# A change to a kernel

A Trainium2 kernel in raw Bass. Each change is traced through the code before it is run; then its result is given, and at the end why.

## The inputs

From the reference program:

~~~python
kernel_name = 'mk_conv_attn_hybrid_d2_conv_nhwc128_r4_65f8a1'
~~~

The reference program's inputs, by name, type and shape:

~~~text
x: float32 [8, 16, 16, 32]
L0_conv_w_in: float32 [32, 32]
L0_conv_b_in: float32 [32]
L0_conv_dw_w: float32 [3, 3, 1, 32]
L0_conv_dw_b: float32 [32]
L0_conv_ln_g: float32 [32]
L0_conv_ln_b: float32 [32]
L0_conv_w_off: float32 [32, 144]
L0_conv_b_off: float32 [144]
L0_conv_w_msk: float32 [32, 72]
L0_conv_b_msk: float32 [72]
L0_conv_w_out: float32 [32, 32]
L0_conv_b_out: float32 [32]
L1_ffn_router_w: float32 [32, 8]
L1_ffn_router_b: float32 [8]
L1_ffn_expert_w: float32 [8, 32, 32]
L1_ffn_expert_b: float32 [8, 32]
~~~

## The kernel

This version passes the check below. Parts that the changes do not touch are left out, as marked.

~~~python
from contextlib import ExitStack
import concourse.bass as bass
from concourse import mybir
F32 = mybir.dt.float32
I32 = mybir.dt.int32
ALU = mybir.AluOpType
ACT = mybir.ActivationFunctionType
AX = mybir.AxisListType.X
NI, H, W, C = 8, 16, 16, 32
P = NI * H
G, GC = 8, 4
K = 3
NP = K * K
NOFF, NMSK = 2 * NP * G, NP * G
NPROJ = NOFF + NMSK
PAD = 2 * NI
D = K
TW = 2 * K - 1
CHUNKS = ((0, 4), (4, 8), (12, 4))
MAXG = 8 * G
HALVES = 2
GA = 2
GI = NI // GA
GT = GI * HALVES
NT = NI * HALVES
NE = 8
GN_EPS, CONV_EPS, LN_EPS = 1e-5, 1e-6, 1e-5
SCORE_BOUND = float(C)
MAGIC = 1597463007.0
OUT_OF_RACE = -1e30
WARM = (12, 12, 8, 4, 16, 6, 24)
def bcast(ap, dim, n):
    shape = list(ap.shape)
    return ap.unsqueeze(dim).to_broadcast(shape[:dim] + [n] + shape[dim:])
def window(x0, nx):
    spans = [(s, max(0, -s - x0), min(nx, W - s - x0)) for s in range(1 - K, K)]
    return sorted(spans, key=lambda t: (t[2] - t[1] != nx, t[0]))
def hybrid_block(nc, a, out):
    with ExitStack() as ctx:
        def sb(name, shape, dt=F32):
            return ctx.enter_context(nc.sbuf_tensor(name, shape, dt))
        def sem(name):
            return ctx.enter_context(nc.semaphore(name))
# ... lines 44 to 50 left out
        expert4 = sb("expert4", [P, NE, C])
# ... lines 52 to 56 left out
        ident = wide_ident[:, PAD:PAD + P]
# ... lines 58 to 62 left out
        neg_bound = sb("neg_bound", [P, 1])
# ... lines 64 to 80 left out
        expert_b_bd = sb("expert_b_bd", [GT * NE, GT, C])
# ... lines 82 to 127 left out
        tok_c = sb("tok_c", [P, NT, C])
        tok_q = sb("tok_q", [P, NT, C])
        tok_v = sb("tok_v", [P, NT])
        tok_d = sb("tok_d", [P, NT])
        tok_r = sb("tok_r", [P, NT])
        tok_ln = sb("tok_ln", [P, NT, C])
        values = sb("values", [P, NT, C + 1])
        lnT = sb("lnT", [P, GA, HALVES, P])
        probs = image_all[:, 0:H // 2, :].rearrange("p y j -> p (y j)").rearrange(
            "p (n h s) -> p n h s", n=NI, h=HALVES)
        att_r = sb("att_r", [P, NT])
        att = sb("att", [P, NT, C])
        tok2 = sb("tok2", [P, NT, C])
        tok2_ln = sb("tok2_ln", [P, NT, C])
        ln2T = sb("ln2T", [P, GA, HALVES, P])
        logit = sb("logit", [P, NT, NE])
        lsame = sb("lsame", [P, NT, NE])
        first = sb("first", [P, NT, NE])
        second = sb("second", [P, NT, NE])
        l_rest = sb("l_rest", [P, NT, NE])
        top = sb("top", [P, 9, NT])
        gate = sb("gate", [P, NT, NE])
        gateT = sb("gateT", [GT * NE, GA, P])
        gated = sb("gated", [P, GT, NE, C])
        moe = sb("moe", [P, NT, C])
        result = sb("result", [P, NT, C])
        nw = sb("nw", [P, 2, GT])
        ps = ctx.enter_context(nc.psum_tensor("ps", [P, 8, 512], F32))
        image_dram = nc.dram_tensor("image_dram", [P, W * C], F32).ap()
        x_in, vec_in, w_in_in, b_in_in, proj_in, tok_in, late_in, img_stored, img_spread, stored = (
            sem(n) for n in ("x_in", "vec_in", "w_in_in", "b_in_in", "proj_in", "tok_in", "late_in",
                             "img_stored", "img_spread", "stored"))
        pool_step, step, table_step = sem("pool_step"), sem("step"), sem("table_step")
        consts, w_in_ready, proj_w_ready, x_tok_ready, late_ready, values_ready = (
            sem(n) for n in ("consts", "w_in_ready", "proj_w_ready", "x_tok_ready", "late_ready",
                             "values_ready"))
        (vec_T, x_mean, x_var, xT_done, conv_done, x_proj_done, conv_T, proj_done, images_done, flag_sum,
         taps_used, sampT_done, conv_out, lnT_done, scores_done, pv_done, ln2T_done, logits_done,
         gateT_done, bias_done, experts_done) = (
            sem(n) for n in ("vec_T", "x_mean", "x_var", "xT_done", "conv_done", "x_proj_done", "conv_T",
                             "proj_done", "images_done", "flag_sum", "taps_used", "sampT_done", "conv_out",
                             "lnT_done", "scores_done", "pv_done", "ln2T_done", "logits_done", "gateT_done",
                             "bias_done", "experts_done"))
        (x_squared, gn_std_ready, conv_squared, conv_std_ready, x_proj_ready, gT_ready, probs_ready, abs_ready,
         hats_ready, over_ready, sampT_ready, tok_squared, tok_std_ready, lnT_ready, exp_done, ln2T_ready,
         tok2_squared, tok2_std_ready, gap_exp, gateT_ready) = (
            sem(n) for n in ("x_squared", "gn_std_ready", "conv_squared", "conv_std_ready", "x_proj_ready",
                             "gT_ready", "probs_ready", "abs_ready", "hats_ready", "over_ready", "sampT_ready",
                             "tok_squared", "tok_std_ready", "lnT_ready", "exp_done", "ln2T_ready",
                             "tok2_squared", "tok2_std_ready", "gap_exp", "gateT_ready"))
        (seg_ready, conv_w_ready, x_summed, x_centred, x_sqsummed, x_normed, xnT_ready, conv_summed, conv_normed,
         logits_read, over_added, flag_ready, taps_ready, samp_ready, tok_centred, tok_summed, tok_normed,
         tok2_centred, tok2_summed, tok2_normed, gap_ready, gate_ready, experts_read, result_ready) = (
            sem(n) for n in ("seg_ready", "conv_w_ready", "x_summed", "x_centred", "x_sqsummed", "x_normed",
                             "xnT_ready", "conv_summed", "conv_normed", "logits_read", "over_added",
# ... lines 183 to 186 left out
        def pbank(b, n=512, at=0):
            return ps[:, b, at:at + n]
        proj_ps = ps[:, :, :].rearrange("p b (t j) -> p (b t) j", t=2)
        CHUNK_SLOT = (12, 4, 0)
        IMG0 = 3
        ACC = (2, 0, 1)
        CONV_OUT = PV = 3
        SCORE = (5, 6)
        EXPERT = ((7, 0), (5, 6, 7, 0))
        ROW_OF = (0, 1, 2, 5, 8)
        def part(buf, ch, per, pattern, **sizes):
            x0, nx = CHUNKS[ch]
            return buf[:, per * x0 * G:per * (x0 + nx) * G].rearrange(pattern, **sizes)
        def hat_of(ch):
            return part(hat, ch, 2 * NP * D, "p (s d j) -> p s d j", s=2 * NP, d=D)
        def tokens_of(t, ga, h, q2):
            return t.rearrange("n y (b q) c -> q (y b) n c", q=4)[2 * h + q2, :, ga * GI:(ga + 1) * GI, :]
        def expert_bank(ga, i):
            return EXPERT[ga][i % len(EXPERT[ga])]
        @block.sync
        def _(sp):
            sp.dma_start(x_rows[:, :], a["x"].rearrange("n y x c -> y n (x c)")).then_inc(x_in, 16)
            sp.dma_start(vec_rows[0:NP, :, :], bcast(a["dw_w"].rearrange("y x o c -> (y x o) c"), 1, 4)).then_inc(vec_in, 16)
            sp.dma_start(w_in4[:, :], a["w_in"].unsqueeze(0).to_broadcast([4, C, C])).then_inc(w_in_in, 16)
            sp.dma_start(proj_raw[0:96, 0:NOFF], a["w_off"].unsqueeze(0).to_broadcast([3, C, NOFF])).then_inc(proj_in, 16)
            sp.dma_start(proj_raw[0:96, NOFF:NPROJ], a["w_msk"].unsqueeze(0).to_broadcast([3, C, NMSK])).then_inc(proj_in, 16)
            sp.dma_start(proj_raw[96:97, 0:NOFF], a["b_off"].unsqueeze(0)).then_inc(proj_in, 16)
            sp.dma_start(proj_raw[96:97, NOFF:NPROJ], a["b_msk"].unsqueeze(0)).then_inc(proj_in, 16)
            sp.dma_start(b_out_all[:, :], a["b_out"].unsqueeze(0).to_broadcast([P, C])).then_inc(tok_in, 16)
            for ga in range(GA):
                for h in range(HALVES):
                    for q2 in range(2):
                        sp.dma_start(x_tok[64 * q2:64 * q2 + 64, ga, h, :, :],
                                     tokens_of(a["x"], ga, h, q2)).then_inc(tok_in, 16)
            for q in range(4):
                sp.dma_start(expert4[q * C:(q + 1) * C, :, :],
                             a["expert_w"].rearrange("e d c -> d e c")).then_inc(late_in, 16)
            sp.dma_start(expert_b8[:, :], a["expert_b"].unsqueeze(0).to_broadcast([GT, NE, C])).then_inc(late_in, 16)
            sp.dma_start(router4[:, :], a["router_w"].unsqueeze(0).to_broadcast([4, C, NE])).then_inc(late_in, 16)
            sp.dma_start(w_out4[:, :], a["w_out"].unsqueeze(0).to_broadcast([4, C, C])).then_inc(late_in, 16)
            sp.dma_start(router_b_all[:, :], a["router_b"].unsqueeze(0).to_broadcast([P, NE])).then_inc(late_in, 16)
            sp.wait_ge(flag_ready, 1)
            far = sp.value_load(flag[0:1, 0:1], min_val=0, max_val=1)
            with sp.If(far > 0):
                sp.wait_ge(x_proj_ready, 1)
                sp.dma_start(image_dram, x_proj[:, :]).then_inc(img_stored, 16)
                sp.wait_ge(img_stored, 16)
                for n in range(NI):
                    sp.dma_start(image_all[n:P:NI, :, :],
                                 image_dram[n:P:NI, :].unsqueeze(0).to_broadcast([H, H, W * C])
                                 ).then_inc(img_spread, 16)
            for ga in range(GA):
                sp.wait_ge(result_ready, ga + 1)
                for q2 in range(2):
                    sp.dma_start(tokens_of(out, ga, 0, q2),
                                 result[64 * q2:64 * q2 + 64, ga * GT:ga * GT + GI, :]).then_inc(stored, 16)
            sp.wait_ge(stored, GA * 4 * 16)
        @block.gpsimd
        def _(g):
            count = [0]
            def then(ins):
                count[0] += 1
                ins.then_inc(pool_step, 1)
                g.wait_ge(pool_step, count[0])
            def where(view, pattern, base, mult, op, fill):
                return g.affine_select(out=view, in_=view, compare_op=op, fill=fill, base=base,
                                       pattern=pattern, channel_multiplier=mult)
            then(g.memset(wide_ident[:, :], 0.0))
            where(wide_ident[:, :], [[-1, P + 2 * PAD]], PAD, 1, ALU.not_equal, 1.0).then_inc(consts, 1)
            g.memset(eps[:, 0:1], GN_EPS)
            g.memset(eps[:, 1:2], CONV_EPS)
            g.memset(neg_bound[:, :], -SCORE_BOUND)
            g.memset(minus_one[:, :], -1.0)
            g.memset(ones[:, :], 1.0)
            g.memset(conv_w[:, :, :, :], 0.0).then_inc(consts, 1)
            g.memset(xnT[:, :, :, :], 0.0).then_inc(consts, 1)
            then(g.memset(quad_mask[:, :], 1.0))
            then(where(quad_mask[:, :], [[-32, 4]], 0, 1, ALU.is_ge, 0.0))
            then(where(quad_mask[:, :], [[32, 4]], 31, -1, ALU.is_ge, 0.0))
            g.wait_ge(w_in_in, 16)
            g.tensor_tensor(w_in_bd[:, :, :], bcast(w_in4[:, :], 1, 4), bcast(quad_mask[:, :], 2, C),
                            ALU.mult).then_inc(w_in_ready, 1)
            then(g.memset(gT[:, 5, :], 0.0))
            g.memset(gT[96:97, :, :], 1.0).then_inc(consts, 1)
            g.wait_ge(consts, 4)
            then(g.tensor_tensor(proj_mask[:, :], quad_mask[0:97, 0:3],
                                 quad_mask[0:97, 3:4].to_broadcast([97, 3]), ALU.add))
            g.wait_ge(proj_in, 4 * 16)
            for q in range(3):
# ... lines 276 to 278 left out
                ins = g.tensor_scalar(proj_w[:, q, NOFF:NPROJ].rearrange("p (s g) -> p s g", g=G),
                                      proj_raw[:, NOFF:NPROJ].rearrange("p (g s) -> p s g", g=G),
                                      proj_mask[:, q:q + 1], None, ALU.mult)
            ins.then_inc(proj_w_ready, 1)
            g.wait_ge(tok_in, 9 * 16)
            xt = x_tok[:, :, :, :, :].rearrange("p a h n c -> p (a h n) c")
            g.tensor_tensor(xt, xt, bcast(b_out_all[:, :], 1, NT), ALU.add).then_inc(x_tok_ready, 1)
            g.wait_ge(late_in, 8 * 16)
            g.tensor_tensor(w_out_bd[:, :, :], bcast(w_out4[:, :], 1, 4), bcast(quad_mask[:, :], 2, C),
                            ALU.mult).then_inc(late_ready, 1)
            g.tensor_tensor(router_bd[:, :, :], bcast(router4[:, :], 1, 4), bcast(quad_mask[:, :], 2, NE),
                            ALU.mult).then_inc(late_ready, 1)
            then(g.memset(tile_mask[:, :], 1.0))
            then(where(tile_mask[:, :], [[-NE, GT]], 0, 1, ALU.is_ge, 0.0))
            then(where(tile_mask[:, :], [[NE, GT]], NE - 1, -1, ALU.is_ge, 0.0))
            g.tensor_tensor(expert_b_bd[:, :, :], bcast(expert_b8[:, :], 1, GT),
                            bcast(tile_mask[:, :], 2, C), ALU.mult).then_inc(late_ready, 1)
            g.memset(values[:, :, C:C + 1], 1.0)
            g.iota(priority[:, :], [[-1, NE]], base=NE, channel_multiplier=0,
                   allow_small_or_imprecise_dtypes=True)
            for x0, nx in CHUNKS:
                g.iota(coord_x[:, NP * x0:NP * (x0 + nx)].rearrange("p (i j x) -> p i j x", i=K, j=K),
                       [[1, K], [0, K], [1, nx]], base=x0 - 1, channel_multiplier=0,
                       allow_small_or_imprecise_dtypes=True)
            g.iota(coord_ky[:, :], [[0, K], [1, K]], base=-1, channel_multiplier=0,
                   allow_small_or_imprecise_dtypes=True)
            g.iota(part_no[:, :], [[0, 1]], base=0, channel_multiplier=1)
            g.iota(pixel_no[:, :], [[1, W]], base=0, channel_multiplier=0,
                   allow_small_or_imprecise_dtypes=True).then_inc(late_ready, 1)
            for ga in range(GA):
                g.wait_ge(tok_normed, ga + 1)
                g.tensor_copy(values[:, ga * GT:(ga + 1) * GT, 0:C],
                              tok_ln[:, ga * GT:(ga + 1) * GT, :]).then_inc(values_ready, 1)
        @block.tensor
        def _(pe):
            def keep_warm(bank, n):
                for _ in range(n):
                    pe.matmul(pbank(bank, P), ident, ident, start=True, stop=True)
            pe.wait_ge(consts, 1)
            keep_warm(7, WARM[0])
            pe.wait_ge(seg_ready, 1)
            pe.wait_ge(x_summed, 1)
            pe.matmul(pbank(0, C), seg_mean[:, :], x_sum[:, :], start=True, stop=True).then_inc(x_mean, 1)
            pe.wait_ge(vec_in, 4 * 16)
            pe.transpose(pbank(1, 12), vec_rows[:, :, :].rearrange("r q c -> r (q c)"),
                         ident[0:12, 0:12]).then_inc(vec_T, 1)
            keep_warm(7, WARM[1])
            pe.wait_ge(x_sqsummed, 1)
            pe.matmul(pbank(0, C), seg_mean[:, :], x_sqsum[:, :], start=True, stop=True).then_inc(x_var, 1)
            keep_warm(7, WARM[2])
            pe.wait_ge(b_in_in, 16)
            pe.wait_ge(consts, 2)
            pe.matmul(pbank(3), ones[0:1, :], bcast(b_in_row[:, :], 1, W), start=True, stop=False,
                      skip_group_check=True)
# ... lines 333 to 348 left out
            ins.then_inc(conv_done, 1)
            pe.wait_ge(w_in_ready, 1)
            for b in range(4):
                ins = pe.matmul(pbank(3, P, b * P), xnT[:, b, 1:1 + H, :], w_in_bd[:, :, :],
# ... lines 353 to 379 left out
            for ch, (x0, nx) in enumerate(CHUNKS):
# ... lines 381 to 385 left out
                for ty in range(TW):
# ... lines 387 to 389 left out
                    for j, (s, lo, hi) in enumerate(window(x0, nx)):
                        ins = pe.matmul(pbank(ACC[ch], (hi - lo) * C, lo * C), ident,
                                        view[:, s + K - 1, lo * C:hi * C],
                                        start=(ty == 0 and j == 0), stop=(ty == TW - 1 and j == TW - 1),
                                        skip_group_check=True)
                    ins.then_inc(taps_used, 1)
            pe.wait_ge(samp_ready, 1)
            for b in range(4):
                ins = pe.transpose(pbank(7, P, b * P), samp[:, b * P:(b + 1) * P], ident)
            ins.then_inc(sampT_done, 1)
            pe.wait_ge(late_ready, 1)
            for ga in range(GA):
                pe.wait_ge(sampT_ready, ga + 1)
                for h in range(HALVES):
                    for q2 in range(2):
                        for n in range(GI):
                            ins = pe.matmul(ps[64 * q2:64 * q2 + 64, CONV_OUT + ga, (h * GI + n) * C:(h * GI + n + 1) * C],
                                            sampT[:, ga * GI + n, :, :], w_out_bd[:, 2 * h + q2, :],
                                            start=True, stop=True)
                ins.then_inc(conv_out, 1)
            keep_warm(7, WARM[6])
            def channels_first(bank, src, ga):
                for h in range(HALVES):
                    i = ga * GT + h * GI
                    t = pe.transpose(pbank(bank, P, h * P), src[:, i:i + GI, :], ident)
                return t
            def scores(n):
                ga, q = n // GI, n % GI
                if n >= 2:
                    pe.wait_ge(exp_done, n - 1)
                for h in range(HALVES):
                    ins = pe.matmul(pbank(SCORE[n % 2], 2 * P, h * 2 * P), lnT[q * C:(q + 1) * C, ga, h, :],
                                    lnT[q * C:(q + 1) * C, ga, :, :], start=True, stop=True)
                ins.then_inc(scores_done, 1)
            def weighted(n):
                ga, q = n // GI, n % GI
                pe.wait_ge(exp_done, n + 1)
                for s in range(HALVES):
                    for h in range(HALVES):
                        ins = pe.matmul(pbank(PV + ga, C + 1, (s * GI + q) * (C + 1)), probs[:, n, h, s * P:(s + 1) * P],
                                        values[:, ga * GT + h * GI + q, :], start=(h == 0), stop=(h == HALVES - 1))
                ins.then_inc(pv_done, 1)
            def router(ga):
                pe.wait_ge(ln2T_ready, ga + 1)
                pe.wait_ge(late_ready, 4)
                for h in range(HALVES):
                    ins = pe.matmul(pbank(1, GI * NE, h * GI * NE), ln2T[:, ga, h, :], router_bd[:, :, :],
                                    start=True, stop=True)
                ins.then_inc(logits_done, 1)
            def expert_bias(ga):
                pe.wait_ge(gate_ready, ga + 1)
                pe.transpose(ps[0:GT * NE, 1, P:2 * P], gate[:, ga * GT:(ga + 1) * GT, :], ident).then_inc(gateT_done, 1)
                pe.wait_ge(gateT_ready, ga + 1)
                pe.matmul(pbank(1, GT * C, 2 * P), gateT[:, ga, :], expert_b_bd[:, :, :], start=True,
                          stop=True).then_inc(bias_done, 1)
            def experts(ga, tiles):
                for i in tiles:
                    h, q = i // GI, i % GI
                    turn = len(EXPERT[ga])
                    if i >= turn:
                        pe.wait_ge(experts_read, ga * GT + i - turn + 1)
                    pe.matmul(pbank(expert_bank(ga, i), NE * C), ln2T[q * C:(q + 1) * C, ga, h, :],
                              expert4[q * C:(q + 1) * C, :, :], start=True, stop=True).then_inc(experts_done, 1)
            for ga in range(GA):
                pe.wait_ge(tok_normed, ga + 1)
                channels_first(2 - ga, tok_ln, ga).then_inc(lnT_done, 1)
                pe.wait_ge(lnT_ready, ga + 1)
                scores(ga * GI)
                scores(ga * GI + 1)
                pe.wait_ge(values_ready, ga + 1)
                weighted(ga * GI)
                scores(ga * GI + 2)
                weighted(ga * GI + 1)
                scores(ga * GI + 3)
                weighted(ga * GI + 2)
                if ga == 1:
                    pe.wait_ge(tok2_normed, 1)
                    channels_first(2, tok2_ln, 0).then_inc(ln2T_done, 1)
                weighted(ga * GI + 3)
            router(0)
            experts(0, range(2))
            expert_bias(0)
            experts(0, range(2, GT))
            pe.wait_ge(tok2_normed, 2)
            channels_first(2, tok2_ln, 1).then_inc(ln2T_done, 1)
            router(1)
            experts(1, range(4))
            expert_bias(1)
            experts(1, range(4, GT))
        @block.scalar
        def _(act):
            def load_table(func, done):
                act.activation(table[:, :], ones[0:1, 0:1], func).then_inc(table_step, 1)
                act.wait_ge(table_step, done)
            for i, name in enumerate(("dw_b", "ln_g", "ln_b")):
                act.dma_start(vec_rows[NP + i:NP + i + 1, :, :],
                              a[name].unsqueeze(0).unsqueeze(0).to_broadcast([1, 4, C])).then_inc(vec_in, 16)
            act.dma_start(b_in_row[:, :], a["b_in"].unsqueeze(0)).then_inc(b_in_in, 16)
            act.wait_ge(consts, 2)
            load_table(ACT.Sqrt, 1)
            act.wait_ge(x_centred, 1)
            act.activation(x_sq[:, :], x_cent[:, :], ACT.Square).then_inc(x_squared, 1)
            act.wait_ge(x_var, 1)
            act.activation(gn_std[:, :], pbank(0, C), ACT.Sqrt, bias=eps[:, 0:1]).then_inc(gn_std_ready, 1)
            act.wait_ge(conv_done, 1)
            act.activation(c_sq[:, :], pbank(2), ACT.Square).then_inc(conv_squared, 1)
            act.wait_ge(conv_summed, 1)
            act.activation(c_std[:, :], c_sum[:, :], ACT.Sqrt, bias=eps[:, 1:2], scale=1.0 / C).then_inc(conv_std_ready, 1)
            load_table(ACT.Gelu, 2)
            act.wait_ge(x_proj_done, 1)
            act.activation(x_proj[:, :], pbank(3), ACT.Copy).then_inc(x_proj_ready, 1)
            act.wait_ge(consts, 4)
            act.wait_ge(conv_w_ready, 1)
            for lo, hi, n in ((0, 2, 96), (2, 5, 96), (5, 6, 32)):
# ... lines 504 to 510 left out
            for ch, (x0, nx) in enumerate(CHUNKS):
# ... lines 512 to 517 left out
                p = part(prob, ch, NP, "p (s j) -> p (s j)", s=NP)
                act.activation(p, p, ACT.Exp).then_inc(probs_ready, 1)
                if ch > 0:
                    act.wait_ge(over_ready, ch)
                act.activation(ab.rearrange("p s (x g) -> p x s g", g=G), off, ACT.Abs).then_inc(abs_ready, 1)
                act.activation(by_x[:, 0], off, ACT.Relu, scale=-1.0)
                act.activation(by_x[:, 2], off, ACT.Relu)
                act.wait_ge(abs_ready, ch + 1)
                act.activation(here[:, :, 1, :], ab, ACT.Copy, bias=1.0, scale=-1.0).then_inc(hats_ready, 1)
                act.activation(over[:, 0:2 * NP * nx * G], absoff[:, 0:2 * NP * nx * G], ACT.Relu,
                               bias=minus_one[:, :], accum_out=over_sum[:, ch:ch + 1]).then_inc(over_ready, 1)
            load_table(ACT.Sqrt, 4)
            act.wait_ge(sampT_done, 1)
            for ga in range(GA):
                act.activation(sampT[:, ga * GI:(ga + 1) * GI, :, :].rearrange("p n y b -> p b y n"),
                               pbank(7).rearrange("p (b y n) -> p b y n", b=4, n=NI)[:, :, :, ga * GI:(ga + 1) * GI],
                               ACT.Copy).then_inc(sampT_ready, 1)
            def squares(ga, centred, squared):
                g = slice(ga * GT, (ga + 1) * GT)
                act.wait_ge(centred, ga + 1)
                act.activation(tok_q[:, g, :], tok_c[:, g, :], ACT.Square).then_inc(squared, 1)
            def deviation(ga, summed, times, ready):
                g = slice(ga * GT, (ga + 1) * GT)
                act.wait_ge(summed, times)
                act.activation(tok_d[:, g], tok_v[:, g], ACT.Sqrt, bias=eps[:, 0:1], scale=1.0 / C).then_inc(ready, 1)
            def exp_scores(n):
                act.wait_ge(scores_done, n + 1)
                act.activation(probs[:, n, :, :].rearrange("p h s -> p (h s)"), pbank(SCORE[n % 2]), ACT.Exp,
                               bias=neg_bound[:, :]).then_inc(exp_done, 1)
            def keep_lnT(dst, ga, bank, done, ready):
                act.wait_ge(done, ga + 1)
                act.activation(dst[:, ga, :, :].rearrange("p h t -> p (h t)"), pbank(bank, 2 * P), ACT.Copy).then_inc(ready, 1)
            def gates(ga):
                g = slice(ga * GT, (ga + 1) * GT)
                act.wait_ge(gap_ready, ga + 1)
                act.activation(top[:, 4, g], top[:, 3, g], ACT.Exp).then_inc(gap_exp, 1)
                act.wait_ge(gateT_done, ga + 1)
                act.activation(gateT[:, ga, :], ps[0:GT * NE, 1, P:2 * P], ACT.Copy).then_inc(gateT_ready, 1)
            squares(0, tok_centred, tok_squared)
            squares(1, tok_centred, tok_squared)
            deviation(0, tok_summed, 1, tok_std_ready)
            deviation(1, tok_summed, 2, tok_std_ready)
            load_table(ACT.Exp, 5)
            keep_lnT(lnT, 0, 2, lnT_done, lnT_ready)
            for n in range(GI):
                exp_scores(n)
            keep_lnT(lnT, 1, 1, lnT_done, lnT_ready)
            exp_scores(GI)
            exp_scores(GI + 1)
            squares(0, tok2_centred, tok2_squared)
            exp_scores(GI + 2)
            exp_scores(GI + 3)
            keep_lnT(ln2T, 0, 2, ln2T_done, ln2T_ready)
            gates(0)
            load_table(ACT.Sqrt, 6)
            squares(1, tok2_centred, tok2_squared)
            deviation(1, tok2_summed, 1, tok2_std_ready)
            load_table(ACT.Exp, 7)
            keep_lnT(ln2T, 1, 2, ln2T_done, ln2T_ready)
            gates(1)
            for ga in range(GA):
                act.wait_ge(result_ready, ga + 1)
                for q2 in range(2):
                    act.dma_start(tokens_of(out, ga, 1, q2),
                                  result[64 * q2:64 * q2 + 64, ga * GT + GI:(ga + 1) * GT, :]).then_inc(stored, 16)
        @block.vector
        def _(v):
            count = [0]
            def then(ins):
                count[0] += 1
                ins.then_inc(step, 1)
                v.wait_ge(step, count[0])
            v.wait_ge(consts, 1)
            then(v.tensor_reduce(same_image[:, :], ident.rearrange("p (y n) -> p n y", n=NI), AX, ALU.add))
            v.tensor_scalar(seg_mean[:, :].rearrange("p (y n) -> p y n", n=NI), bcast(same_image[:, :], 1, H),
# ... lines 593 to 608 left out
            v.tensor_reduce(x_sqsum[:, :], x_sq[:, :].rearrange("p (x c) -> p c x", c=C), AX,
                            ALU.add).then_inc(x_sqsummed, 1)
            v.wait_ge(consts, 2)
            taps_c = vec_cols[:, 0:NP].rearrange("p (s d) -> p d s", s=K)
            v.tensor_scalar(conv_bias[:, :], ones[:, :], vec_cols[:, 9:10], 0.25, ALU.mult, ALU.mult)
            def tap_weights(xi):
                q = slice(32 * xi, 32 * xi + 32)
                return v.tensor_tensor(conv_w[q, :, xi:xi + K, :],
                                       centring[q, :].unsqueeze(1).unsqueeze(1).to_broadcast([32, K, K, C]),
                                       bcast(taps_c[q, :, :], 3, C), ALU.mult)
# ... lines 619 to 636 left out
            def mask_logits(ch):
                x0, nx = CHUNKS[ch]
                slot = CHUNK_SLOT[ch]
                v.wait_ge(proj_done, ch + 1)
                logits = proj_ps[:, slot:slot + nx, NOFF:NPROJ]
                lm = l_max[:, x0 * G:(x0 + nx) * G].rearrange("p (x g) -> p x g", g=G)
                then(v.tensor_reduce(lm, logits.rearrange("p x (s g) -> p x g s", g=G), AX, ALU.max))
                v.tensor_tensor(part(prob, ch, NP, "p (s x g) -> p x s g", s=NP, g=G),
                                logits.rearrange("p x (s g) -> p x s g", g=G), bcast(lm, 2, NP),
                                ALU.subtract).then_inc(logits_read, 1)
            def denominators(ch):
                x0, nx = CHUNKS[ch]
                j = slice(x0 * G, (x0 + nx) * G)
                v.wait_ge(probs_ready, ch + 1)
                then(v.tensor_reduce(den[:, j], part(prob, ch, NP, "p (s j) -> p j s", s=NP), AX, ALU.add))
                v.reciprocal(rden[:, j], den[:, j])
# ... lines 653 to 664 left out
                    def pair(kx, d0, d1):
                        return (bcast(weight[:, dy, kx * K:(kx + 1) * K, :], 2, d1 - d0),
                                hats[:, kx * K:(kx + 1) * K, d0:d1, :])
# ... lines 668 to 746 left out
                def nearness(coords, number):
                    v.tensor_scalar(gen_d[:, :], coords[:, :], number, 1.0, ALU.subtract, ALU.add)
                    v.drain()
                    v.tensor_scalar(gen_q[:, :], gen_d[:, :], -1.0, 2.0, ALU.mult, ALU.add)
                    v.drain()
                    v.tensor_tensor(gen_d[:, :], gen_d[:, :], gen_q[:, :], ALU.min)
                    v.drain()
# ... lines 754 to 777 left out
            for ch, (x0, nx) in enumerate(CHUNKS):
                v.wait_ge(taps_used, (ch + 1) * TW)
                ins = v.tensor_tensor(samp[:, x0 * C:(x0 + nx) * C].rearrange("p (j c) -> p j c", c=GC),
                                      pbank(ACC[ch], nx * C).rearrange("p (j c) -> p j c", c=GC),
                                      bcast(rden[:, x0 * G:(x0 + nx) * G], 2, GC), ALU.mult)
            ins.then_inc(samp_ready, 1)
            def group(ga):
                return slice(ga * GT, (ga + 1) * GT)
            def centre(ga, src, centred):
                g = group(ga)
                then(v.tensor_reduce(tok_s[:, g], src[:, g, :], AX, ALU.add))
                v.scalar_tensor_tensor(out=tok_c[:, g, :], in0=bcast(tok_s[:, g], 2, C), scalar=-1.0 / C,
                                       in1=src[:, g, :], op0=ALU.mult, op1=ALU.add).then_inc(centred, 1)
            def sum_squares(ga, squared):
                v.wait_ge(squared, ga + 1)
                return v.tensor_reduce(tok_v[:, group(ga)], tok_q[:, group(ga), :], AX, ALU.add)
            def scale(ga, dst, normed):
                g = group(ga)
                v.tensor_tensor(dst[:, g, :], tok_c[:, g, :], bcast(tok_r[:, g], 2, C), ALU.mult).then_inc(normed, 1)
            def by_deviation(ga, dst, ready, times, normed):
                v.wait_ge(ready, times)
                then(v.reciprocal(tok_r[:, group(ga)], tok_d[:, group(ga)]))
                scale(ga, dst, normed)
            def inv_sqrt(y, src, factor, epsilon):
                var, t = nw[:, 0, :], nw[:, 1, :]
                then(v.tensor_scalar(var, src, factor, epsilon, ALU.mult, ALU.add))
                then(v.tensor_scalar(t.bitcast(I32), var.bitcast(I32), 1, None, ALU.logical_shift_right))
                then(v.tensor_scalar(y.bitcast(I32), t.bitcast(I32), -1.0, MAGIC, ALU.mult, ALU.add))
                for _ in range(3):
                    then(v.scalar_tensor_tensor(out=t, in0=y, scalar=-0.5, in1=y, op0=ALU.mult, op1=ALU.mult))
                    then(v.tensor_tensor(t, t, var, ALU.mult))
                    then(v.scalar_tensor_tensor(out=y, in0=t, scalar=1.5, in1=y, op0=ALU.add, op1=ALU.mult))
            v.wait_ge(x_tok_ready, 1)
            for ga in range(GA):
                v.wait_ge(conv_out, ga + 1)
                then(v.tensor_tensor(tok[:, group(ga), :], pbank(CONV_OUT + ga, GT * C).rearrange("p (t c) -> p t c", c=C),
                                     x_tok[:, ga, :, :, :].rearrange("p h n c -> p (h n) c"), ALU.add))
                centre(ga, tok, tok_centred)
            for ga in range(GA):
                sum_squares(ga, tok_squared).then_inc(tok_summed, 1)
            for ga in range(GA):
                by_deviation(ga, tok_ln, tok_std_ready, ga + 1, tok_normed)
            def attended(ga):
                g = group(ga)
                v.wait_ge(pv_done, (ga + 1) * GI)
                o = pbank(PV + ga, GT * (C + 1)).rearrange("p (t c) -> p t c", c=C + 1)
                then(v.reciprocal(att_r[:, g], o[:, :, C]))
                then(v.tensor_tensor(att[:, g, :], o[:, :, 0:C], bcast(att_r[:, g], 2, C), ALU.mult))
                then(v.tensor_tensor(tok2[:, g, :], att[:, g, :], tok[:, g, :], ALU.add))
                centre(ga, tok2, tok2_centred)
            def choose(ga):
                g = group(ga)
                v.wait_ge(logits_done, ga + 1)
                v.wait_ge(late_ready, 4)
                then(v.tensor_tensor(logit[:, g, :], pbank(1, GT * NE).rearrange("p (t e) -> p t e", e=NE),
                                     bcast(router_b_all[:, :], 1, GT), ALU.add))
                def pick(src, m, r, chosen):
                    same = lsame[:, g, :]
                    then(v.tensor_reduce(top[:, m, g], src, AX, ALU.max))
                    if m:
                        v.tensor_tensor(top[:, 3, g], top[:, m, g], top[:, 0, g], ALU.subtract).then_inc(gap_ready, 1)
                    then(v.tensor_tensor(same, src, bcast(top[:, m, g], 2, NE), ALU.is_equal))
                    then(v.tensor_tensor(same, same, bcast(priority[:, :], 1, GT), ALU.mult))
                    then(v.tensor_reduce(top[:, r, g], same, AX, ALU.max))
                    then(v.tensor_tensor(chosen, same, bcast(top[:, r, g], 2, NE), ALU.is_equal))
                pick(logit[:, g, :], 0, 1, first[:, g, :])
                then(v.scalar_tensor_tensor(out=l_rest[:, g, :], in0=first[:, g, :], scalar=OUT_OF_RACE,
                                            in1=logit[:, g, :], op0=ALU.mult, op1=ALU.add))
                pick(l_rest[:, g, :], 2, 8, second[:, g, :])
                v.wait_ge(gap_exp, ga + 1)
                then(v.tensor_scalar(top[:, 5, g], top[:, 4, g], 1.0, None, ALU.add))
                then(v.reciprocal(top[:, 6, g], top[:, 5, g]))
                v.tensor_tensor(first[:, g, :], first[:, g, :], bcast(top[:, 6, g], 2, NE), ALU.mult)
                then(v.tensor_tensor(top[:, 7, g], top[:, 4, g], top[:, 6, g], ALU.mult))
                then(v.tensor_tensor(second[:, g, :], second[:, g, :], bcast(top[:, 7, g], 2, NE), ALU.mult))
                v.tensor_tensor(gate[:, g, :], first[:, g, :], second[:, g, :], ALU.add).then_inc(gate_ready, 1)
                v.wait_ge(gate_ready, ga + 1)
            def mixture(ga):
                g = group(ga)
                for i in range(GT):
                    v.wait_ge(experts_done, ga * GT + i + 1)
                    v.tensor_tensor(gated[:, i, :, :], pbank(expert_bank(ga, i), NE * C).rearrange("p (e c) -> p e c", e=NE),
                                    bcast(gate[:, ga * GT + i, :], 2, C), ALU.mult).then_inc(experts_read, 1)
                    if i == 3:
                        v.wait_ge(bias_done, ga + 1)
                        v.tensor_tensor(tok2[:, g, :], pbank(1, GT * C, 2 * P).rearrange("p (t c) -> p t c", c=C),
                                        tok2[:, g, :], ALU.add)
                    if i % 4 == 3:
                        v.wait_ge(experts_read, ga * GT + i + 1)
                        ins = v.tensor_reduce(moe[:, ga * GT + i - 3:ga * GT + i + 1, :],
                                              gated[:, i - 3:i + 1, :, :].rearrange("p t e c -> p t c e"), AX, ALU.add)
                then(ins)
                v.tensor_tensor(result[:, g, :], moe[:, g, :], tok2[:, g, :], ALU.add).then_inc(result_ready, 1)
            attended(0)
            then(sum_squares(0, tok2_squared))
            inv_sqrt(tok_r[:, group(0)], tok_v[:, group(0)], 1.0 / C, LN_EPS)
            scale(0, tok2_ln, tok2_normed)
            choose(0)
            mixture(0)
            attended(1)
            sum_squares(1, tok2_squared).then_inc(tok2_summed, 1)
            by_deviation(1, tok2_ln, tok2_std_ready, 1, tok2_normed)
            choose(1)
            mixture(1)
_ARGS = {"x": "x", "L0_conv_w_in": "w_in", "L0_conv_b_in": "b_in", "L0_conv_dw_w": "dw_w",
         "L0_conv_dw_b": "dw_b", "L0_conv_ln_g": "ln_g", "L0_conv_ln_b": "ln_b", "L0_conv_w_off": "w_off",
         "L0_conv_b_off": "b_off", "L0_conv_w_msk": "w_msk", "L0_conv_b_msk": "b_msk",
         "L0_conv_w_out": "w_out", "L0_conv_b_out": "b_out", "L1_ffn_router_w": "router_w",
         "L1_ffn_router_b": "router_b", "L1_ffn_expert_w": "expert_w", "L1_ffn_expert_b": "expert_b"}
def kernel(**inputs):
# ... lines 888 to 892 left out
    for name, short in _ARGS.items():
        arr = np.ascontiguousarray(inputs[name])
        arrays[f"in_{short}"] = arr
        aps[short] = nc.dram_tensor(f"in_{short}", arr.shape, F32, kind="ExternalInput").ap()
    out = nc.dram_tensor("out_dram", (NI, H, W, C), F32, kind="ExternalOutput").ap()
# ... lines 898 to 900 left out
~~~

## The check

Each version is built for the chip and then run in the instruction-level simulator with its race detector on. The run must end, and the outputs must be finite and agree with the reference within bounds. A version can fail by a data race, a semaphore race, a deadlock, NaN or inf, wrong values, a read of memory that it has not written, or a refusal by the build. The simulator fills memory that was never written with NaN and refuses most reads of bytes that still belong to an earlier tile. The race detector takes semaphore waits and drains, with what follows from them, as order. Queue order serves between TensorE's matmuls and transposes, except in the row-tile case below; on another engine it does not order a compute instruction's write after an earlier compute instruction's read, whatever the distance. It also counts as data races, when nothing orders them, two engines on one PSUM bank and 32-partition quadrant, reads included; two matmuls from different row tiles of one tiling mode into one bank and quadrant; and two Pool instructions in which different Q7 cores both read or both write the same 16 partitions, the cores being counted from each operand's start partition. A wait on an engine's compute instruction covers its earlier compute instructions. Most reads of SBUF or PSUM bytes last written under another tensor's name are refused, padding included.

## Change 1, to the kernel above

~~~diff
--- before.py
+++ after.py
@@ -28,7 +28,7 @@
 SCORE_BOUND = float(C)
 MAGIC = 1597463007.0
 OUT_OF_RACE = -1e30
-WARM = (12, 12, 8, 4, 16, 6, 24)
+WARM = (2, 6, 6, 4, 8, 2, 12)
 def bcast(ap, dim, n):
     shape = list(ap.shape)
     return ap.unsqueeze(dim).to_broadcast(shape[:dim] + [n] + shape[dim:])
@@ -131,10 +131,11 @@
         tok_d = sb("tok_d", [P, NT])
         tok_r = sb("tok_r", [P, NT])
         tok_ln = sb("tok_ln", [P, NT, C])
-        values = sb("values", [P, NT, C + 1])
         lnT = sb("lnT", [P, GA, HALVES, P])
         probs = image_all[:, 0:H // 2, :].rearrange("p y j -> p (y j)").rearrange(
             "p (n h s) -> p n h s", n=NI, h=HALVES)
+        att_d = sb("att_d", [P, NT])
+        attT = sb("attT", [P, GA, HALVES * P])
         att_r = sb("att_r", [P, NT])
         att = sb("att", [P, NT, C])
         tok2 = sb("tok2", [P, NT, C])
@@ -148,8 +149,8 @@
         top = sb("top", [P, 9, NT])
         gate = sb("gate", [P, NT, NE])
         gateT = sb("gateT", [GT * NE, GA, P])
-        gated = sb("gated", [P, GT, NE, C])
-        moe = sb("moe", [P, NT, C])
+        gated = sb("gated", [P, GI, HALVES, NE, C])
+        moe = sb("moe", [P, GA, GI * HALVES, C])
         result = sb("result", [P, NT, C])
         nw = sb("nw", [P, 2, GT])
         ps = ctx.enter_context(nc.psum_tensor("ps", [P, 8, 512], F32))
@@ -158,22 +159,21 @@
             sem(n) for n in ("x_in", "vec_in", "w_in_in", "b_in_in", "proj_in", "tok_in", "late_in",
                              "img_stored", "img_spread", "stored"))
         pool_step, step, table_step = sem("pool_step"), sem("step"), sem("table_step")
-        consts, w_in_ready, proj_w_ready, x_tok_ready, late_ready, values_ready = (
-            sem(n) for n in ("consts", "w_in_ready", "proj_w_ready", "x_tok_ready", "late_ready",
-                             "values_ready"))
+        consts, w_in_ready, proj_w_ready, x_tok_ready, late_ready = (
+            sem(n) for n in ("consts", "w_in_ready", "proj_w_ready", "x_tok_ready", "late_ready"))
         (vec_T, x_mean, x_var, xT_done, conv_done, x_proj_done, conv_T, proj_done, images_done, flag_sum,
-         taps_used, sampT_done, conv_out, lnT_done, scores_done, pv_done, ln2T_done, logits_done,
+         taps_used, sampT_done, conv_out, lnT_done, scores_done, pv_done, att_done, ln2T_done, logits_done,
          gateT_done, bias_done, experts_done) = (
             sem(n) for n in ("vec_T", "x_mean", "x_var", "xT_done", "conv_done", "x_proj_done", "conv_T",
                              "proj_done", "images_done", "flag_sum", "taps_used", "sampT_done", "conv_out",
-                             "lnT_done", "scores_done", "pv_done", "ln2T_done", "logits_done", "gateT_done",
+                             "lnT_done", "scores_done", "pv_done", "att_done", "ln2T_done", "logits_done", "gateT_done",
                              "bias_done", "experts_done"))
         (x_squared, gn_std_ready, conv_squared, conv_std_ready, x_proj_ready, gT_ready, probs_ready, abs_ready,
-         hats_ready, over_ready, sampT_ready, tok_squared, tok_std_ready, lnT_ready, exp_done, ln2T_ready,
+         hats_ready, over_ready, sampT_ready, tok_squared, tok_std_ready, lnT_ready, exp_done, attT_ready, ln2T_ready,
          tok2_squared, tok2_std_ready, gap_exp, gateT_ready) = (
             sem(n) for n in ("x_squared", "gn_std_ready", "conv_squared", "conv_std_ready", "x_proj_ready",
                              "gT_ready", "probs_ready", "abs_ready", "hats_ready", "over_ready", "sampT_ready",
-                             "tok_squared", "tok_std_ready", "lnT_ready", "exp_done", "ln2T_ready",
+                             "tok_squared", "tok_std_ready", "lnT_ready", "exp_done", "attT_ready", "ln2T_ready",
                              "tok2_squared", "tok2_std_ready", "gap_exp", "gateT_ready"))
         (seg_ready, conv_w_ready, x_summed, x_centred, x_sqsummed, x_normed, xnT_ready, conv_summed, conv_normed,
          logits_read, over_added, flag_ready, taps_ready, samp_ready, tok_centred, tok_summed, tok_normed,
@@ -192,7 +192,7 @@
         ACC = (2, 0, 1)
         CONV_OUT = PV = 3
         SCORE = (5, 6)
-        EXPERT = ((7, 0), (5, 6, 7, 0))
+        EXPERT = (7, 0, 5, 6)
         ROW_OF = (0, 1, 2, 5, 8)
         def part(buf, ch, per, pattern, **sizes):
             x0, nx = CHUNKS[ch]
@@ -201,8 +201,6 @@
             return part(hat, ch, 2 * NP * D, "p (s d j) -> p s d j", s=2 * NP, d=D)
         def tokens_of(t, ga, h, q2):
             return t.rearrange("n y (b q) c -> q (y b) n c", q=4)[2 * h + q2, :, ga * GI:(ga + 1) * GI, :]
-        def expert_bank(ga, i):
-            return EXPERT[ga][i % len(EXPERT[ga])]
         @block.sync
         def _(sp):
             sp.dma_start(x_rows[:, :], a["x"].rearrange("n y x c -> y n (x c)")).then_inc(x_in, 16)
@@ -293,7 +291,6 @@
             then(where(tile_mask[:, :], [[NE, GT]], NE - 1, -1, ALU.is_ge, 0.0))
             g.tensor_tensor(expert_b_bd[:, :, :], bcast(expert_b8[:, :], 1, GT),
                             bcast(tile_mask[:, :], 2, C), ALU.mult).then_inc(late_ready, 1)
-            g.memset(values[:, :, C:C + 1], 1.0)
             g.iota(priority[:, :], [[-1, NE]], base=NE, channel_multiplier=0,
                    allow_small_or_imprecise_dtypes=True)
             for x0, nx in CHUNKS:
@@ -305,10 +302,6 @@
             g.iota(part_no[:, :], [[0, 1]], base=0, channel_multiplier=1)
             g.iota(pixel_no[:, :], [[1, W]], base=0, channel_multiplier=0,
                    allow_small_or_imprecise_dtypes=True).then_inc(late_ready, 1)
-            for ga in range(GA):
-                g.wait_ge(tok_normed, ga + 1)
-                g.tensor_copy(values[:, ga * GT:(ga + 1) * GT, 0:C],
-                              tok_ln[:, ga * GT:(ga + 1) * GT, :]).then_inc(values_ready, 1)
         @block.tensor
         def _(pe):
             def keep_warm(bank, n):
@@ -424,11 +417,15 @@
             def weighted(n):
                 ga, q = n // GI, n % GI
                 pe.wait_ge(exp_done, n + 1)
-                for s in range(HALVES):
-                    for h in range(HALVES):
-                        ins = pe.matmul(pbank(PV + ga, C + 1, (s * GI + q) * (C + 1)), probs[:, n, h, s * P:(s + 1) * P],
-                                        values[:, ga * GT + h * GI + q, :], start=(h == 0), stop=(h == HALVES - 1))
+                for h in range(HALVES):
+                    ins = pe.matmul(ps[q * C:(q + 1) * C, PV + ga, 0:HALVES * P], tok_ln[:, ga * GT + h * GI + q, :],
+                                    probs[:, n, h, :], start=(h == 0), stop=(h == HALVES - 1))
                 ins.then_inc(pv_done, 1)
+            def att_to_tokens(ga):
+                pe.wait_ge(attT_ready, ga + 1)
+                for h in range(HALVES):
+                    ins = pe.transpose(pbank(PV + ga, P, (HALVES + h) * P), attT[:, ga, h * P:(h + 1) * P], ident)
+                ins.then_inc(att_done, 1)
             def router(ga):
                 pe.wait_ge(ln2T_ready, ga + 1)
                 pe.wait_ge(late_ready, 4)
@@ -442,40 +439,40 @@
                 pe.wait_ge(gateT_ready, ga + 1)
                 pe.matmul(pbank(1, GT * C, 2 * P), gateT[:, ga, :], expert_b_bd[:, :, :], start=True,
                           stop=True).then_inc(bias_done, 1)
-            def experts(ga, tiles):
-                for i in tiles:
-                    h, q = i // GI, i % GI
-                    turn = len(EXPERT[ga])
-                    if i >= turn:
-                        pe.wait_ge(experts_read, ga * GT + i - turn + 1)
-                    pe.matmul(pbank(expert_bank(ga, i), NE * C), ln2T[q * C:(q + 1) * C, ga, h, :],
-                              expert4[q * C:(q + 1) * C, :, :], start=True, stop=True).then_inc(experts_done, 1)
+            def experts(ga):
+                for q in range(GI):
+                    if ga > 0:
+                        pe.wait_ge(experts_read, (ga - 1) * GI + q + 1)
+                    for h in range(HALVES):
+                        ins = pe.matmul(pbank(EXPERT[q], NE * C, h * NE * C), ln2T[q * C:(q + 1) * C, ga, h, :],
+                                        expert4[q * C:(q + 1) * C, :, :], start=True, stop=True)
+                    ins.then_inc(experts_done, 1)
             for ga in range(GA):
                 pe.wait_ge(tok_normed, ga + 1)
                 channels_first(2 - ga, tok_ln, ga).then_inc(lnT_done, 1)
-                pe.wait_ge(lnT_ready, ga + 1)
-                scores(ga * GI)
-                scores(ga * GI + 1)
-                pe.wait_ge(values_ready, ga + 1)
-                weighted(ga * GI)
-                scores(ga * GI + 2)
-                weighted(ga * GI + 1)
-                scores(ga * GI + 3)
-                weighted(ga * GI + 2)
-                if ga == 1:
+            pe.wait_ge(lnT_ready, 1)
+            scores(0)
+            scores(1)
+            for n in range(NI):
+                if n == NI - 1:
                     pe.wait_ge(tok2_normed, 1)
                     channels_first(2, tok2_ln, 0).then_inc(ln2T_done, 1)
-                weighted(ga * GI + 3)
+                weighted(n)
+                if n + 2 < NI:
+                    if n + 2 == GI:
+                        pe.wait_ge(lnT_ready, 2)
+                    scores(n + 2)
+                if n == GI:
+                    att_to_tokens(0)
             router(0)
-            experts(0, range(2))
+            experts(0)
+            att_to_tokens(1)
             expert_bias(0)
-            experts(0, range(2, GT))
             pe.wait_ge(tok2_normed, 2)
             channels_first(2, tok2_ln, 1).then_inc(ln2T_done, 1)
             router(1)
-            experts(1, range(4))
+            experts(1)
             expert_bias(1)
-            experts(1, range(4, GT))
         @block.scalar
         def _(act):
             def load_table(func, done):
@@ -541,9 +538,16 @@
                 act.wait_ge(summed, times)
                 act.activation(tok_d[:, g], tok_v[:, g], ACT.Sqrt, bias=eps[:, 0:1], scale=1.0 / C).then_inc(ready, 1)
             def exp_scores(n):
+                ga, q = n // GI, n % GI
                 act.wait_ge(scores_done, n + 1)
-                act.activation(probs[:, n, :, :].rearrange("p h s -> p (h s)"), pbank(SCORE[n % 2]), ACT.Exp,
-                               bias=neg_bound[:, :]).then_inc(exp_done, 1)
+                for h in range(HALVES):
+                    i = ga * GT + h * GI + q
+                    ins = act.activation(probs[:, n, h, :], pbank(SCORE[n % 2], 2 * P, h * 2 * P), ACT.Exp,
+                                         bias=neg_bound[:, :], accum_out=att_d[:, i:i + 1])
+                ins.then_inc(exp_done, 1)
+            def keep_attT(ga):
+                act.wait_ge(pv_done, (ga + 1) * GI)
+                act.activation(attT[:, ga, :], pbank(PV + ga, HALVES * P), ACT.Copy).then_inc(attT_ready, 1)
             def keep_lnT(dst, ga, bank, done, ready):
                 act.wait_ge(done, ga + 1)
                 act.activation(dst[:, ga, :, :].rearrange("p h t -> p (h t)"), pbank(bank, 2 * P), ACT.Copy).then_inc(ready, 1)
@@ -559,15 +563,16 @@
             deviation(1, tok_summed, 2, tok_std_ready)
             load_table(ACT.Exp, 5)
             keep_lnT(lnT, 0, 2, lnT_done, lnT_ready)
-            for n in range(GI):
+            keep_lnT(lnT, 1, 1, lnT_done, lnT_ready)
+            for n in range(GI + 1):
                 exp_scores(n)
-            keep_lnT(lnT, 1, 1, lnT_done, lnT_ready)
-            exp_scores(GI)
+            keep_attT(0)
             exp_scores(GI + 1)
+            exp_scores(GI + 2)
             squares(0, tok2_centred, tok2_squared)
-            exp_scores(GI + 2)
             exp_scores(GI + 3)
             keep_lnT(ln2T, 0, 2, ln2T_done, ln2T_ready)
+            keep_attT(1)
             gates(0)
             load_table(ACT.Sqrt, 6)
             squares(1, tok2_centred, tok2_squared)
@@ -819,10 +824,11 @@
                 by_deviation(ga, tok_ln, tok_std_ready, ga + 1, tok_normed)
             def attended(ga):
                 g = group(ga)
-                v.wait_ge(pv_done, (ga + 1) * GI)
-                o = pbank(PV + ga, GT * (C + 1)).rearrange("p (t c) -> p t c", c=C + 1)
-                then(v.reciprocal(att_r[:, g], o[:, :, C]))
-                then(v.tensor_tensor(att[:, g, :], o[:, :, 0:C], bcast(att_r[:, g], 2, C), ALU.mult))
+                v.wait_ge(exp_done, (ga + 1) * GI)
+                then(v.reciprocal(att_r[:, g], att_d[:, g]))
+                v.wait_ge(att_done, ga + 1)
+                o = pbank(PV + ga, GT * C, HALVES * P).rearrange("p (t c) -> p t c", c=C)
+                then(v.tensor_tensor(att[:, g, :], o, bcast(att_r[:, g], 2, C), ALU.mult))
                 then(v.tensor_tensor(tok2[:, g, :], att[:, g, :], tok[:, g, :], ALU.add))
                 centre(ga, tok2, tok2_centred)
             def choose(ga):
@@ -854,29 +860,32 @@
                 v.wait_ge(gate_ready, ga + 1)
             def mixture(ga):
                 g = group(ga)
-                for i in range(GT):
-                    v.wait_ge(experts_done, ga * GT + i + 1)
-                    v.tensor_tensor(gated[:, i, :, :], pbank(expert_bank(ga, i), NE * C).rearrange("p (e c) -> p e c", e=NE),
-                                    bcast(gate[:, ga * GT + i, :], 2, C), ALU.mult).then_inc(experts_read, 1)
-                    if i == 3:
+                by_image = gate[:, g, :].rearrange("p (h q) e -> p q h e", h=HALVES)
+                for q in range(GI):
+                    v.wait_ge(experts_done, ga * GI + q + 1)
+                    v.tensor_tensor(gated[:, q, :, :, :], pbank(EXPERT[q]).rearrange("p (h e c) -> p h e c", h=HALVES, e=NE),
+                                    bcast(by_image[:, q, :, :], 3, C), ALU.mult).then_inc(experts_read, 1)
+                    if q == 1:
                         v.wait_ge(bias_done, ga + 1)
                         v.tensor_tensor(tok2[:, g, :], pbank(1, GT * C, 2 * P).rearrange("p (t c) -> p t c", c=C),
                                         tok2[:, g, :], ALU.add)
-                    if i % 4 == 3:
-                        v.wait_ge(experts_read, ga * GT + i + 1)
-                        ins = v.tensor_reduce(moe[:, ga * GT + i - 3:ga * GT + i + 1, :],
-                                              gated[:, i - 3:i + 1, :, :].rearrange("p t e c -> p t c e"), AX, ALU.add)
+                    if q % 2:
+                        v.wait_ge(experts_read, ga * GI + q + 1)
+                        ins = v.tensor_reduce(moe[:, ga, (q - 1) * HALVES:(q + 1) * HALVES, :],
+                                              gated[:, q - 1:q + 1, :, :, :].rearrange("p q h e c -> p (q h) c e"), AX, ALU.add)
                 then(ins)
-                v.tensor_tensor(result[:, g, :], moe[:, g, :], tok2[:, g, :], ALU.add).then_inc(result_ready, 1)
+                v.tensor_tensor(result[:, g, :].rearrange("p (h q) c -> p q h c", h=HALVES),
+                                moe[:, ga, :, :].rearrange("p (q h) c -> p q h c", h=HALVES),
+                                tok2[:, g, :].rearrange("p (h q) c -> p q h c", h=HALVES), ALU.add).then_inc(result_ready, 1)
             attended(0)
             then(sum_squares(0, tok2_squared))
             inv_sqrt(tok_r[:, group(0)], tok_v[:, group(0)], 1.0 / C, LN_EPS)
             scale(0, tok2_ln, tok2_normed)
             choose(0)
-            mixture(0)
             attended(1)
             sum_squares(1, tok2_squared).then_inc(tok2_summed, 1)
             by_deviation(1, tok2_ln, tok2_std_ready, 1, tok2_normed)
+            mixture(0)
             choose(1)
             mixture(1)
 _ARGS = {"x": "x", "L0_conv_w_in": "w_in", "L0_conv_b_in": "b_in", "L0_conv_dw_w": "dw_w",
~~~

### Trace

1. The diff, hunk by hunk.
- `WARM`: fewer warm-up matmuls.
- SBUF: `values` is removed. `att_d` [P,16] and `attT` [P,2,256] are added. `gated` and `moe` are reshaped to image-major order.
- Semaphores: `values_ready` is removed. `att_done` and `attT_ready` are added.
- `EXPERT = (7, 0, 5, 6)`, one bank per image, both halves in it. `expert_bank` is removed.
- Pool: the memset and the copies of `values` are removed.
- PE: `weighted` writes 32 partitions × 256 columns of bank 3+ga. `att_to_tokens` is new and writes columns 256:512. `experts` works by image. The PE order is rewritten.
- ACT: `exp_scores` runs two activations with `accum_out`. `keep_attT` is new. The order is changed.
- DVE: `attended` reads `att_d` and the transposed result. `mixture` works by image. `mixture(0)` moves behind `by_deviation(1, ...)`.

2. Space and removed waits. `values` took 16*33*4 = 2112 bytes. `att_d` plus `attT` take 64 + 2048 = 2112, so the total stays. `values` has no reader left, because `weighted` now takes `tok_ln`. PE waits `tok_normed` 1 and 2 before any `weighted`, which covers the writes of `tok_ln`.

3. Attention values. In `scores(n)` half h has queries of half h on partitions and all 256 tokens along the free dimension. Each activation's accumulator gives the row sum for index ga*8 + h*4 + q, which is the tile index of `tok_ln`. The scores are symmetric, so `probs[:, n, h, :]` also serves as key half h against all queries. `weighted` with stationary `tok_ln` tile [128,32] and moving [128,256] gives channels × queries in partitions 32q..32q+31. Two halves accumulate with start at h=0. Different q lie in different quadrants, so one group's `start` does not clear another's bits. Each `weighted` uses all 128 rows, so row tiles do not differ. After four images, bank 3+ga columns 0:256 are written on all 128 partitions.

4. Does anything collide on banks 3 and 4? `keep_attT(0)` waits `pv_done` 4 and reads bank 3, while PE may run `weighted(4)` in bank 4. `att_to_tokens(0)` writes bank 3 only after `attT_ready` 1. DVE reads bank 3 after `att_done` 1. For ga=1, `keep_attT(1)` waits `pv_done` 8, and `att_to_tokens(1)` waits `attT_ready` 2. The earlier conv outputs in both banks were read by DVE before `tok_normed`. These close. The transpose of tile h yields tokens × (q,c), matching `"p (t c) -> p t c"` with t = h*4+q.

5. Deadlock, first trips. PE: lnT transposes into banks 2 and 1, then `scores(0)`, `scores(1)`. n=0: `weighted(0)` needs `exp_done` 1, `scores(2)` needs 1. n=2: `weighted(2)`, `lnT_ready` 2 (ACT does it before any exp), `scores(4)`. n=4: `weighted(4)` needs `exp_done` 5, ACT's fifth exp; `scores(6)` needs 5; then `attT_ready` 1, which ACT gives after exp 4 with `pv_done` 4 already issued. No cycle here.

6. Deadlock, late trips. ACT runs exps 5 and 6, then `squares(0, tok2_centred, ...)`, which needs `attended(0)` and hence `att_done` 1, given at n=4. DVE then reaches `tok2_normed` 1, which PE awaits at n=7. `weighted(7)` needs `exp_done` 8, given after those squares. ACT then does `keep_lnT(ln2T, 0...)`, `keep_attT(1)` and `gates(0)`. PE's `router(0)` and `experts(0)` need no later event. `att_to_tokens(1)` gets `attT_ready` 2. `choose(0)` needs `gap_exp` 1 from `gates(0)`, and `expert_bias(0)` needs `gate_ready` 1. DVE's `attended(1)` gets `att_done` 2. ACT's `squares(1)` follows `gateT_done` 1. `by_deviation(1)` gets the deviation. The order completes without a cycle.

7. Expert banks. `experts(0)` has no wait. Bank 7: its `sampT` readers ended before `conv_out`. Bank 0: read by DVE before `samp_ready`. Bank 5 last held `scores(6)`, read by `exp_done` 7, awaited in `weighted(6)`. Bank 6 held `scores(7)`, covered by `exp_done` 8. In `experts(1)`, q waits `experts_read` q+1, the DVE read of that bank in `mixture(0)`. Each bank takes two 256-column matmuls from one row tile. No fault.

8. Mixture layout. `gated[:, q]` is (h,e,c), `by_image[:, q]` is (h,e) broadcast over c. The reductions at q=1 and q=3 give moe indices q*2+h. The final add permutes `result` and `tok2` with `(h q)` and moe with `(q h)`, all to q,h,c. The shapes agree.

9. Bank 1 is shared by router logits (columns 0:64), `gateT` (128:256) and the bias (256:512). Who orders the DVE read of the bias against the next PE write? The read is in `mixture(0)` at q=1: `v.wait_ge(bias_done, ga + 1)` then `v.tensor_tensor(tok2[:, g, :], pbank(1, GT * C, 2 * P)...`. The next PE write is `router(1)`: `pe.matmul(pbank(1, GI * NE, h * GI * NE), ln2T[:, ga, h, :], ...)`, on all 128 partitions of bank 1.

10. What `router(1)` waits for: `tok2_normed` 2 before the transposes, then `ln2T_ready` 2 and `late_ready` 4. `ln2T_ready` 2 comes from ACT's `keep_lnT(ln2T, 1, 2, ...)`, which waits `ln2T_done` 2, which follows `tok2_normed` 2. Formerly `mixture(0)` preceded `attended(1)` on DVE, so that increment covered the bias read. Now DVE runs `by_deviation(1, tok2_ln, ..., tok2_normed)` first and `mixture(0)` after it. The chain ends at an event before the read.

11. Could another wait close it? PE's waits on `experts_read` are inside `experts(1)`, issued after `router(1)`. ACT's earlier waits in that chain are `gateT_done` 1, `tok2_centred` 2 and `tok2_summed` 1, all signalled before `mixture(0)`. `bias_done` orders only the bias matmul before the read. Nothing orders the read before `router(1)`.

12. The columns differ (256:512 against 0:64), but the Trainium skill's PSUM page says two engines on the same bank and 32-partition quadrant collide even at disjoint columns. The check counts that pair as a data race. DVE must do two `gated` multiplies before the bias read, while PE, ACT, PE do transposes, copy and router: real overlap is possible too.

13. Remaining places. `router(1)` against ACT's read of `gateT`: closed by `gateT_ready` 1 in `expert_bias(0)`. `choose(1)` reads bank 1 after `logits_done` 2, and `expert_bias(1)` waits `gate_ready` 2. Bank 2's second tok2 transpose comes after `ln2T_ready` 1. `tok_r`, `tok_c` and `tok2` group 1 are apart from group 0.

14. The forecast: one fault, the unordered bank 1 pair of `mixture(0)`'s bias read and `router(1)`'s write. It holds on every schedule as a missing order, and no earlier failure was found. The detector should report a data race.

Verdict before the run: it fails with a data race (chance of passing: 4 in 100).

### Result

The version failed with a data race.

~~~text
PsumBankConflict: PSUM bank conflict (core 0): PE WRITE(ps) and the earlier DVE READ(ps) both use PSUM bank 1, partitions 0-31, and nothing orders them: the earlier instruction is DVE instruction #186 and engine PE is only synchronized with DVE instructions through #183.
Prior Instruction I-1064 : DVE TensorTensor wait:S[bias_done]>=1 out=[dt.float32@tok2_set:[[512, 128], [1, 256]]] in=[dt.float32@ps_set+768:[[4096, 128], [1, 256]], dt.float32@tok2_set:[[512, 128], [1, 256]]] op=AluOpType.add 
Current Instruction I-494 :  PE Matmult wait:S[late_ready]>=4 out=[dt.float32@ps_set+512:[[4096, 128], [1, 32]]] in=[dt.float32@router_bd_set:[[32, 128], [1, 32]], dt.float32@ln2T_set+256:[[512, 128], [1, 128]]] start_tensor_calc=True stop_tensor_calc=True tile_size=(128, 128) tile_position=(0, 0) 
~~~

## Trying a fix

Steps 9 to 11 found it. DVE instruction #186, the `bias_done` add reading `ps_set+768`, is the bias read in `mixture(0)`; PE's I-494, writing `ps_set+512`, is `router(1)`, ordered only through #183. A wait on `experts_read` 3, the next DVE increment after the read, supplies the order.

~~~diff
--- before.py
+++ after.py
@@ -471,4 +471,5 @@
             pe.wait_ge(tok2_normed, 2)
             channels_first(2, tok2_ln, 1).then_inc(ln2T_done, 1)
+            pe.wait_ge(experts_read, 3)
             router(1)
             experts(1)
~~~

The third `experts_read` increment is the `gated` multiply at q=2, issued after the bias read at q=1, so the wait covers that read; count 2 would come just before it. The new wait risks a deadlock, but `mixture(0)` through q=2 needs only `experts_done` 3, `bias_done` 1 and events that PE signals before the wait. The later waits in `experts(1)` stay valid and the move of `mixture(0)` is kept. A fault hidden behind the first remains the main risk. Chance of passing: 93 in 100.

The patched version passed the check.

The run confirms that a wait for `experts_read` 3 before `router(1)` removes the race; the patched version was not run on a chip. The patch cures the fault. It gives up overlap of `router(1)` with `mixture(0)` up to the q=2 multiply, one multiply and a reduction past the read. An increment on the bias add itself would be tighter. The list after "needs only" is incomplete: `mixture(0)` also follows `by_deviation(1, ...)`, which waits for ACT's `tok2_std_ready`. PE has already waited for `tok2_normed` 2, which comes after that event, so the new wait still closes no cycle.

## Why change 1 failed

The deciding rule stands in the stated check and in the Trainium skill's PSUM page: two engines on one bank and quadrant collide, even at disjoint columns.

In the passing kernel `mixture(0)` came before the increment of `tok2_normed` to 2. In addition, `experts(0, range(2, GT))` waited up to `experts_read` 6, past the read at i = 3. Both protections are gone.

On a chip the overlap depends on timing (not run). Where it happens, the skill's page gives error 1004 and mostly wrong reads, so harm is possible.

The trace in hindsight. Steps 9 to 12 decided it, and they hold. Recounted: 2112 bytes on each side, `scores(6)` waiting for `exp_done` 5, bank 5 freed by `exp_done` 7, logits in columns 0:64 and bias in 256:512. Step 10 names one former protection; the `experts_read` waits in the old `experts(0, range(2, GT))` were another, and step 11 looks only at the new ones. The patched version, which adds only one wait, supports the closures of steps 3 to 8 and 13 as far as the check goes. None of the deciding steps rested on left-out lines.

To carry over. When a consumer block is moved behind a semaphore increment on its own engine, list the PSUM accesses in that block and check which wait still orders each one before the next access by another engine to the same bank and quadrant, whatever columns are used. Count waits deleted from a rewritten loop as lost protection too.
